# A change to a kernel

A Trainium2 kernel in raw Bass. Each change is traced through the code before it is run; then its result is given, and at the end why.

## The inputs

The reference program's inputs, by name, type and shape:

~~~text
L0_attn_x: float32 [16, 256, 128]
L0_attn_w_qkv: float32 [128, 384]
L0_attn_b_qkv: float32 [384]
L0_attn_w_out: float32 [128, 128]
L0_attn_b_out: float32 [128]
L0_attn_w1_rpe: float32 [1, 32]
L0_attn_b1_rpe: float32 [32]
L0_attn_w2_rpe: float32 [32, 16]
L0_attn_b2_rpe: float32 [16]
L0_ffn_router_weight: float32 [8, 128]
L0_ffn_router_bias: float32 [8]
L0_ffn_gate_up_proj: float32 [8, 128, 512]
L0_ffn_gate_up_bias: float32 [8, 512]
L0_ffn_down_proj: float32 [8, 256, 128]
L0_ffn_down_bias: float32 [8, 128]
L1_attn_qk_w: float32 [128, 256]
L1_attn_qk_b: float32 [256]
L1_attn_v_w: float32 [128, 128]
L1_attn_cproj_w: float32 [128, 128]
L1_attn_resid_gain: float32 [1, 16, 1, 1]
L1_attn_skip_gain: float32 [1, 16, 1, 1]
L1_attn_centre_gain: float32 [1, 16, 1, 1]
L1_ffn_W: float32 [128, 128]
L1_ffn_b: float32 [128]
L1_ffn_V_r: float32 [128, 32]
L1_ffn_C: float32 [128, 32]
~~~

## The kernel

This version passes the check below. Parts that the changes do not touch are left out, as marked.

~~~python
from contextlib import ExitStack
import concourse.bass as bass
from concourse import mybir
ALU = mybir.AluOpType
ACT = mybir.ActivationFunctionType
F32 = mybir.dt.float32
BF16 = mybir.dt.bfloat16
U32 = mybir.dt.uint32
I32 = mybir.dt.int32
AX = mybir.AxisListType
P = 128
B, T, D = 16, 256, 128
# ... lines 13 to 15 left out
E, I = 8, 256
# ... lines 17 to 44 left out
class Step:
# ... lines 46 to 51 left out
    def has(self, d=0):
        return 0 <= self.k + d < self.count
    def buf(self, d=0):
        return (self.k + d) % self.period
class Shared:
    pass
def build(nc, x_in, w_qkv, b_qkv, w_out, b_out, w1_rpe, b1_rpe, w2_rpe, b2_rpe, router_w, router_b,
          gu_w, gu_b, down_w, down_b, qk_w, qk_b, v_w, cproj_w, resid, skip, centre, f_w, f_b, f_v, f_c,
          consts, rel, out):
    with ExitStack() as ctx:
# ... lines 62 to 72 left out
        v.ps = ctx.enter_context(nc.psum_tensor("ps", [P, 8, 512], F32))
        v.x = sb("x", [P, NT, D])
        v.rows = sb("rows", [P, NT, D + 2])
        v.gate = v.rows[:, :, 0:D]
        v.xnT = sb("xnT", [P, NT * P])
        v.probs = sb("probs", [P, 8, 1024])
        v.qs = sb("qs", [P, 3, H, T], BF16)
        v.ks = sb("ks", [P, 3, H, T], BF16)
# ... lines 81 to 84 left out
        v.cst = sb("cst", [P, C_ALL])
        v.eyeb = sb("eyeb", [P, P], BF16)
        v.maskA = sb("maskA", [P, P], BF16)
        v.maskB = sb("maskB", [P, P], BF16)
# ... lines 89 to 111 left out
        v.mres = sb("mres", [P, H, 2])
        v.m3 = sb("m3", [P, PARTS, H, 2], BF16)
        v.mT = sb("mT", [PARTS * 2 * H, P], BF16)
        v.rden = sb("rden", [P, T])
        v.on = sb("on", [P, T])
        v.yt = sb("yt", [P, T])
        v.stat = sb("stat", [P, 4, NT])
        v.zrow = sb("zrow", [PARTS, T], BF16)
        v.eps = sb("eps", [P, 1])
        v.wgu = v.qs[:, 1:3].rearrange("p b h t -> p (b h t)").bitcast(F32).rearrange("p (e n) -> p e n", e=E)
        v.wdn = v.ks[:, 1].rearrange("p h t -> p (h t)").bitcast(F32).rearrange("p (e c n) -> p e c n", e=E, c=2)
        v.biases = v.tabA[:].rearrange("p h u -> p (h u)")[:, 0:BIASES * P]
        v.w_load, v.b_zero, v.b_load = sem("ex_weights"), sem("ex_bias_zero"), sem("ex_biases")
        v.squares = v.probs[:, 6:8, :].rearrange("p a b -> p (a b)").rearrange("p (t d) -> p t d", d=D)
        v.vcen = v.tabA[:, 0:6, 0:256].bitcast(F32).rearrange("p (b c) n -> p b c n", c=2)
        v.scratch = v.probs[:, 0:6, :].rearrange("p a b -> p (a b)")
        v.bias_f = nc.dram_tensor("bias_f", (H, REL), F32, kind="Internal")
        v.bias_r = nc.dram_tensor("bias_r", (H, REL), BF16, kind="Internal")
        v.parts_d = nc.dram_tensor("parts_d", (3, 2, PARTS, P, T), BF16, kind="Internal")
        v.bias3_d = nc.dram_tensor("bias3_d", (PARTS, BIASES, P), BF16, kind="Internal")
        v.slots_in = nc.dram_tensor("slots_in", (SLOT_TILES * P, D + 2), F32, kind="Internal")
        v.mixed = nc.dram_tensor("mixed", (SPARE + TOPK * B * T, D), F32, kind="Internal")
        v.max_d = nc.dram_tensor("max_d", (3, PARTS, H, 2, P), BF16, kind="Internal")
        setup(nc, v)
        attention(nc, v, 0)
        experts(nc, v)
        middle(nc, v)
        attention(nc, v, 1)
def setup(nc, v):
    sem = v.sem
    ps, cst, x, gate, xnT, stat = v.ps, v.cst, v.x, v.gate, v.xnT, v.stat
    at = [0]
    def take(n, rows=P):
        at[0] += n
        assert at[0] <= v.scratch.shape[1]
        return v.scratch[0:rows, at[0] - n:at[0]]
    hid, relb = take(2 * REL, RPE + 1), take(2 * REL, RPE)
    w2, w2p, rpc = take(H, RPE + 1), take(H, RPE + 1), take(2, RPE)
    bfw, brv = take(REL, H), take(REL // 2, H).bitcast(BF16)
    wqkv, wqk = take(3 * P), take(2 * P)
    rows = take(6 * P, 1).rearrange("p (a b) -> p a b", b=P)
    rowsp = take(6 * P, 1).rearrange("p (a b) -> p a b", b=P)
    gains = take(3 * H).rearrange("p (a h) -> p a h", h=H)
    bor, bvb, fw = take(P, 1), take(P), take(P)
    fv, fc, fvT, fcT, rw = take(RANK), take(RANK), take(P, RANK), take(P, RANK), take(P, E)
    flipb = take(P // 2).bitcast(BF16)
    zero = take(D + 2)
    braw = v.qkf[0:BIASES, 0, 0:P]
    b3 = v.qk3[0:BIASES, 0, :, 0:P]
    ones128 = fw
    rt = v.scratch[:, 0:7 * NT * E].rearrange("p (k t e) -> p k t e", k=7, e=E)
    small = v.scratch[:, 7 * NT * E:7 * NT * E + 4 * NT + 3 * E]
    eye = cst[:, C_EYE:C_EYE + P]
    flip = cst[:, C_FLIP:C_FLIP + P]
    tabs = (v.tabA[:].rearrange("p h u -> p (h u)"), v.tabB[:].rearrange("p h u -> p (h u)"))
    NB = H * TAB // 512
    c_load = sem("su_consts")
    x_load = [sem("su_x0"), sem("su_x1")]
    r_load = sem("su_rpe")
    w_load = sem("su_weights")
    copied = sem("su_copied")
# ... lines 173 to 189 left out
    with nc.Block() as block:
        def small_weights(dve):
# ... lines 192 to 199 left out
            nc.vector.tensor_copy(bvb, v.cols[:, 2:3].broadcast_to([P, P])).then_inc(small_cp, 1)
# ... lines 201 to 204 left out
        def routing(dve, meanwhile):
# ... lines 206 to 208 left out
            rank = cst[:, C_RANK:C_RANK + E].unsqueeze(1).broadcast_to([P, NT, E])
# ... lines 210 to 214 left out
            def wide(a):
                return a.unsqueeze(2).broadcast_to([P, NT, E])
# ... lines 217 to 223 left out
            step(nc.vector.tensor_tensor(L, ps[:, 7, 0:NT * E].rearrange("p (t e) -> p t e", e=E),
                                         v.rb[:].unsqueeze(1).broadcast_to([P, NT, E]), ALU.add))
# ... lines 226 to 238 left out
            step(nc.vector.tensor_tensor(more, cnt.unsqueeze(2).broadcast_to([P, E, NT]),
                                         cst[:, C_TILES:C_TILES + NT].unsqueeze(1).broadcast_to([P, E, NT]), ALU.is_gt))
# ... lines 241 to 245 left out
            step(nc.vector.scalar_tensor_tensor(run, tiles.unsqueeze(1).broadcast_to([P, NT, E]), float(P), run,
                                                ALU.mult, ALU.add))
            for k, hot in enumerate((one1, one2)):
# ... lines 249 to 251 left out
                step(nc.vector.tensor_scalar(v.rowid[:, k, :], cst[:, C_ROWS:C_SPARE], float(k * B * T), None, ALU.add))
            own = one1.rearrange("p t e -> p (t e)")[0:1, 0:SLOT_TILES]
            step(nc.vector.tensor_scalar(own, cst[0:1, C_TILES + NT:C_ROWS], ends[0:1, 0:1], None, ALU.is_ge))
            for e in range(1, E - 1):
                step(nc.vector.scalar_tensor_tensor(own, cst[0:1, C_TILES + NT:C_ROWS], ends[0:1, e:e + 1], own,
# ... lines 257 to 263 left out
        def _(sp):
# ... lines 265 to 267 left out
            sp.dma_start(cst[:, :], v.consts[:, :]).then_inc(c_load, 16)
# ... lines 269 to 310 left out
            sp.dma_start(v.slots_in[:, :].rearrange("(t p) d -> p t d", p=P),
                         zero.unsqueeze(1).broadcast_to([P, SLOT_TILES, D + 2])).then_inc(eb_load, 16)
            sp.wait_ge(eb_load, 80)
        @block.gpsimd
        def _(pool):
            nc.gpsimd.memset(v.zrow[:], 0.0).then_inc(zeroed, 1)
            for buf in range(3):
                nc.gpsimd.memset(v.qs[:, buf].bitcast(F32), 0.0).then_inc(zeroed, 1)
                nc.gpsimd.memset(v.ks[:, buf].bitcast(F32), 0.0).then_inc(zeroed, 1)
# ... lines 320 to 325 left out
            nc.gpsimd.memset(v.ks[32:64].rearrange("p b h t -> p (b h t)").bitcast(F32), PAIR_OF_ONES).then_inc(zeroed, 1)
        @block.vector
        def _(dve):
# ... lines 329 to 341 left out
            nc.vector.tensor_copy(v.eyeb[:], eye).then_inc(copied, 1)
            nc.vector.tensor_copy(v.maskA[:], cst[:, C_MA:C_MA + P]).then_inc(copied, 1)
            nc.vector.tensor_copy(v.maskB[:], cst[:, C_MB:C_MB + P]).then_inc(copied, 1)
# ... lines 345 to 359 left out
            nc.vector.tensor_copy(rowsp[:, 5, :].rearrange("p (h d) -> p h d", d=HD),
                                  gains[0:1, 0, :].unsqueeze(2).broadcast_to([1, H, HD])).then_inc(copied, 1)
            nc.vector.tensor_copy(v.wv0[:], wqkv[:, 2 * P:3 * P]).then_inc(copied, 1)
            vw = v.wv1[:, 0, :].rearrange("p (h d) -> p h d", d=HD)
            nc.vector.tensor_tensor(v.wvs[:].rearrange("p (h d) -> p h d", d=HD), vw,
                                    gains[:, 1, :].unsqueeze(2).broadcast_to([P, H, HD]), ALU.mult).then_inc(copied, 1)
            nc.vector.scalar_tensor_tensor(v.wv1[:, 1, :].rearrange("p (h d) -> p h d", d=HD), vw, -1.0,
                                           gains[:, 2, :].unsqueeze(2).broadcast_to([P, H, HD]),
# ... lines 368 to 377 left out
        def _(act):
            act.wait_ge(router_mm, 1)
            nc.scalar.activation(v.rwT[:], ps[:, 3, 0:E], ACT.Copy).then_inc(router_cp, 1)
            def transposed(groups):
                for g in groups:
                    act.wait_ge(tr, g + 1)
                    nc.scalar.activation(xnT[:, 512 * g:512 * g + 512], ps[:, 4 + g % 2, :], ACT.Copy).then_inc(trc, 1)
# ... lines 385 to 401 left out
        def _(pe):
# ... lines 403 to 415 left out
            for g in range(G + 1):
                if g < G:
# ... lines 418 to 420 left out
                    for c in range(4):
                        mm = nc.tensor.transpose(ps[:, 4 + g % 2, P * c:P * c + P], gate[:, 4 * g + c, :], eye)
                    mm.then_inc(tr, 1)
                if g >= 1:
                    pe.wait_ge(trc, g)
                    for t in range(4 * g - 4, 4 * g):
                        mm = nc.tensor.matmul(ps[:, 7, E * t:E * t + E], xnT[:, P * t:P * t + P], v.rwT[:],
                                              start=(t == 0), stop=True, skip_group_check=True)
                    mm.then_inc(lg, 1)
# ... lines 430 to 434 left out
            for k in range(2 * NB):
# ... lines 436 to 442 left out
                if k == NB - 1:
# ... lines 444 to 447 left out
                    nc.tensor.matmul(ps[:, 0, 0:NT * E], cst[:, C_BEFORE:C_BEFORE + P], both, start=True, stop=True)
# ... lines 449 to 451 left out
def layernorm_vector(nc, dve, v, ln, sq, rs, x_load, half):
    a = slice(16 * half, 16 * half + 16)
    xh, gh = v.x[:, a, :], v.gate[:, a, :]
    s, var, r, m = (v.stat[:, k, a] for k in range(4))
# ... lines 456 to 461 left out
    nc.vector.tensor_tensor(gh, xh, m.unsqueeze(2).broadcast_to([P, 16, D]), ALU.subtract).then_inc(ln, 1)
# ... lines 463 to 467 left out
    nc.vector.tensor_tensor(gh, gh, r.unsqueeze(2).broadcast_to([P, 16, D]), ALU.mult).then_inc(ln, 1)
def layernorm_square(nc, act, v, ln, sq, half):
    act.wait_ge(ln, 6 * half + 4)
    nc.scalar.activation(v.squares, v.gate[:, 16 * half:16 * half + 16, :], ACT.Square).then_inc(sq, 1)
def layernorm_root(nc, act, v, ln, rs, half):
    a = slice(16 * half, 16 * half + 16)
    act.wait_ge(ln, 6 * half + 5)
    nc.scalar.activation(v.stat[:, 2, a], v.stat[:, 1, a], ACT.Sqrt, bias=v.eps[:, 0:1], scale=1.0 / D).then_inc(rs, 1)
# ... lines 476 to 483 left out
def experts(nc, v):
    sem = v.sem
    ps, cst, wgu, wdn, biases = v.ps, v.cst, v.wgu, v.wdn, v.biases
    eye = cst[:, C_EYE:C_EYE + P]
    at = [0]
    def take(n):
        at[0] += n
        return v.probs[:].rearrange("p a b -> p (a b)")[:, at[0] - n:at[0]]
# ... lines 492 to 511 left out
    with nc.Block() as block:
        @block.sync
        def _(sp):
            def body(s):
                if s.has(1):
                    b = s.buf(1)
# ... lines 518 to 523 left out
        def _(pe):
# ... lines 525 to 530 left out
            def body(s):
                if s.has():
                    e = expert(s, 0)
                if s.has(1):
                    b = s.buf(1)
# ... lines 536 to 539 left out
                if s.has():
                    b = s.buf() % 2
# ... lines 542 to 550 left out
                if s.has(-2):
                    b = s.buf(-2) % 2
# ... lines 553 to 555 left out
                    for c in range(2):
                        mm = nc.tensor.transpose(ps[:, 4 + b, P * c:P * c + P], ac[:, b, P * c:P * c + P], eye)
                    mm.then_inc(a_full, 1)
                if s.has(-3):
                    b = s.buf(-3) % 2
# ... lines 561 to 571 left out
        def _(act):
            def body(s):
                if s.has(1):
                    b = s.buf(1) % 2
# ... lines 576 to 579 left out
                if s.has(-2):
                    b = s.buf(-2) % 2
# ... lines 582 to 585 left out
                if s.has():
                    b = s.buf() % 2
# ... lines 588 to 593 left out
        def _(dve):
            def body(s):
                if s.has():
                    b = s.buf() % 2
# ... lines 598 to 604 left out
                if s.has(-1):
                    b = s.buf(-1) % 2
# ... lines 607 to 612 left out
                if s.has(-3):
                    dve.wait_ge(dn_full, s.n(-3) + 1)
                    if s.has(-7):
                        dve.wait_ge(y_store[s.buf(-7) % 4], 16 * (2 * s.turn(-7) + s.buf(-7) // 4 + 1))
                    b = s.buf(-3)
                    nc.vector.tensor_tensor(rows[:, b:b + 1], xg[:, b, D:D + 1], cst[:, C_SPARE + b:C_SPARE + b + 1], ALU.max
# ... lines 619 to 623 left out
        def _(pool):
            def body(s):
                if s.has(-4):
                    pool.wait_ge(y_evac, 2 * (s.n(-4) + 1))
                if s.has():
                    b = s.buf() % 2
# ... lines 630 to 633 left out
                if s.has(-4):
                    b = s.buf(-4)
# ... lines 636 to 640 left out
def middle(nc, v):
    sem = v.sem
    ps, gate, x, xnT, cst, stat = v.ps, v.gate, v.x, v.xnT, v.cst, v.stat
    eye = cst[:, C_EYE:C_EYE + P]
# ... lines 645 to 660 left out
    with nc.Block() as block:
# ... lines 662 to 671 left out
        def _(pool):
            for g in range(G + 1):
                if g in (5, 6):
                    nc.gpsimd.memset(v.qs[:, g - 4].bitcast(F32), 0.0).then_inc(cleared, 1)
                if g == 7:
                    nc.gpsimd.memset(v.ks[:, 1].bitcast(F32), 0.0).then_inc(cleared, 1)
# ... lines 678 to 687 left out
            nc.gpsimd.memset(v.ks[32:64, 1].bitcast(F32), PAIR_OF_ONES).then_inc(cleared, 1)
        @block.vector
        def _(dve):
            def residual(g):
# ... lines 692 to 694 left out
                nc.vector.tensor_tensor(z, z, tiles(gate, g), ALU.mult).then_inc(res, 1)
# ... lines 696 to 698 left out
                nc.vector.tensor_reduce(stat[:, 0, 4 * g:4 * g + 4], tiles(x, g), AX.X, ALU.add).then_inc(res, 1)
                dve.wait_ge(res, n + 3)
                nc.vector.tensor_scalar(stat[:, 3, 4 * g:4 * g + 4], stat[:, 0, 4 * g:4 * g + 4], 1.0 / D, None, ALU.mult
                                        ).then_inc(res, 1)
                dve.wait_ge(res, n + 4)
                nc.vector.tensor_tensor(tiles(gate, g), tiles(x, g),
                                        stat[:, 3, 4 * g:4 * g + 4].unsqueeze(2).broadcast_to([P, 4, D]), ALU.subtract
                                        ).then_inc(res, 1)
            def variance(g):
                dve.wait_ge(sqd, g + 1)
                nc.vector.tensor_reduce(stat[:, 1, 4 * g:4 * g + 4], four(sqr[:, g % 2]), AX.X, ALU.add).then_inc(var, 1)
            def normalise(g):
                r = stat[:, 2, 4 * g:4 * g + 4]
# ... lines 712 to 714 left out
                nc.vector.tensor_tensor(tiles(gate, g), tiles(gate, g), r.unsqueeze(2).broadcast_to([P, 4, D]), ALU.mult
                                        ).then_inc(nrm, 1)
            def silu(g):
                dve.wait_ge(s2, g + 1)
                nc.vector.tensor_tensor(tiles(gate, g), four(ps[:, 4 + g % 4, :]), tiles(gate, g), ALU.mult).then_inc(gd, 1)
# ... lines 720 to 724 left out
        def _(act):
# ... lines 726 to 730 left out
            def square(g):
# ... lines 732 to 734 left out
                nc.scalar.activation(four(sqr[:, g % 2]), tiles(gate, g), ACT.Square).then_inc(sqd, 1)
            def root(g):
                if g % 2:
                    act.wait_ge(var, g + 1)
                    nc.scalar.activation(stat[:, 2, 4 * g - 4:4 * g + 4], stat[:, 1, 4 * g - 4:4 * g + 4], ACT.Sqrt,
                                         bias=v.eps[:, 0:1], scale=1.0 / D).then_inc(sqt, 1)
            def transposed(g):
                act.wait_ge(tr, g + 1)
                nc.scalar.activation(xnT[:, 512 * g:512 * g + 512], ps[:, g % 4, :], ACT.Copy).then_inc(trc, 1)
            def ffn_sigmoid(g):
                act.wait_ge(fm, g + 1)
                nc.scalar.activation(tiles(gate, g), four(ps[:, 4 + g % 4, :]), ACT.Sigmoid).then_inc(s2, 1)
# ... lines 747 to 751 left out
        def _(pe):
            for g in range(G):
# ... lines 754 to 756 left out
                for c in range(4):
                    mm = nc.tensor.transpose(ps[:, g % 4, P * c:P * c + P], gate[:, 4 * g + c, :], eye)
                mm.then_inc(tr, 1)
# ... lines 760 to 762 left out
                nc.tensor.matmul(ps[:, 4 + g % 4, :], v.onesb[:], fb.unsqueeze(1).broadcast_to([P, 4, D]),
                                 start=True, stop=False, skip_group_check=True)
                for c in range(4):
                    t = 4 * g + c
                    o = ps[:, 4 + g % 4, D * c:D * c + D]
                    mm = nc.tensor.matmul(o, xnT[:, P * t:P * t + P], v.feff[:], start=False, stop=True,
                                          skip_group_check=True)
                mm.then_inc(fm, 1)
class Units:
# ... lines 772 to 779 left out
    def slot(self, k, pos):
        return (len(self.order) * k + pos) % 3
    def before(self, k, pos):
        n = len(self.order) * k + pos - 3
# ... lines 784 to 790 left out
def attention(nc, v, layer):
    U = Units(8 if layer == 0 else 6)
    NU = U.count
    ps, x, gate, xnT, probs, qs, ks = v.ps, v.x, v.gate, v.xnT, v.probs, v.qs, v.ks
    cst, vpad, onespad, cols, xb, vcen = v.cst, v.vpad, v.onespad, v.cols, v.xb, v.vcen
    qkf, qkr, qk3, mx, mres, m3, mT = v.qkf, v.qkr, v.qk3, v.mx, v.mres, v.m3, v.mT
    rden, on, yt, eyeb, maskA, maskB = v.rden, v.on, v.yt, v.eyeb, v.maskA, v.maskB
    wqk, wo = (v.wqk0, v.wo0) if layer == 0 else (v.wqk1, v.wo1)
    bq, bk = (0, 1) if layer == 0 else (3, 4)
    ring = ps[:, 0:6, :].rearrange("p (s b) n -> p s (b n)", s=3)
    od = ps[:, 6, :]
    misc = ps[:, 7, :]
    def sem(name):
        return v.sem(f"l{layer}_{name}")
    full = {"A": sem("a_full"), "B": sem("b_full")}
    used = {"A": sem("a_used"), "B": sem("b_used")}
    exp_done = sem("exp_done") if layer == 0 else used["B"]
    pv_done = sem("pv_done")
    if layer:
        added = sem("added")
        sum_done = sem("sum_done")
    qk_full, v_full = sem("qk_full"), sem("v_full")
    y_full, mt_full = sem("y_full"), sem("mt_full")
    qk_evac, v_evac = sem("qk_evac"), sem("v_evac")
    y_evac, mt_evac = sem("y_evac"), sem("mt_evac")
    s1_done, r1_done, s2_done, s3_done = sem("s1"), sem("r1"), sem("s2"), sem("s3")
    xb_done = sem("xb")
    max_parts = sem("max_parts")
    rd_done, on_done = sem("rd"), sem("on")
    part_st = [sem(f"part_st{i}") for i in range(3)]
    stack_ld = [sem(f"stack_ld{i}") for i in range(3)]
    max_st = [sem(f"max_st{i}") for i in range(3)]
    max_ld = [sem(f"max_ld{i}") for i in range(3)]
    if layer == 0:
        sorted_in = sem("sorted_in")
        labelled = sem("labelled")
    else:
        e_full, e_evac = sem("e_full"), sem("e_evac")
        fin_done = sem("fin")
        out_st = [sem(f"out_st{i}") for i in range(3)]
    STACK_DMAS = 7
    GROUPS = 4
    LOOP = 3
    MISC = ["QK", "V", "E", "Y", "M"] if layer else ["QK", "V", "Y", "M"]
    LAG = {"QK": 1, "V": 0, "E": -2, "Y": -2, "M": 0}
    EVAC = {"QK": qk_evac, "V": v_evac, "Y": y_evac, "M": mt_evac}
    if layer:
        EVAC["E"] = e_evac
    COUNT = {"QK": 2, "V": 3 if layer else 2, "E": 1, "Y": 1, "M": 1}
    def misc_free(eng, s, use):
        at = MISC.index(use)
        for back in range(0, -3, -1):
            for m in reversed(MISC[:at] if back == 0 else MISC):
                if s.has(back + LAG[m]):
                    eng.wait_ge(EVAC[m], COUNT[m] * (s.n(back + LAG[m]) + 1))
                    return
    def heads_of(kind, j):
        if layer == 0:
            return range(4 * (j // 2), 4 * (j // 2) + 4), j % 2, T
        if j < 4:
            return range(4 * j, 4 * j + 4), (1 if kind == "A" else 0), T
        return range(8 * (j - 4), 8 * (j - 4) + 8), (0 if kind == "A" else 1), P
    def emit(eng, body):
        pipeline(eng, body, -1, LOOP, 4, B + 1, 3, B)
    with nc.Block() as block:
        @block.sync
        def _(sp):
            def ahead(*counts):
                return [c if isinstance(c, int) else sp.snap(sp.to_reg(c)) for c in counts]
            def stacks(s):
                b = s.buf(1)
                made, stored, scored = ahead(s.n(1) + 1, 16 * (s.turn(1) + 1), NU * (s.n(-2) + 1))
# ... lines 863 to 868 left out
                for row, n in ((0, 3), (3, 2), (5, 1)):
                    sp.dma_start(qs[8 * row:8 * (row + n), b], part[0, 0:8 * n]).then_inc(stack_ld[b], 16)
                for row, c, n in ((0, 0, 3), (3, 1, 2), (5, 2, 1)):
                    sp.dma_start(ks[8 * row:8 * (row + n), b],
                                 part[1, 8 * c:8 * c + 8].unsqueeze(0).broadcast_to([n, HD, H, T])).then_inc(stack_ld[b], 16)
                sp.dma_start(qs[QROWS:QROWS + PARTS, b], v.zrow[:].unsqueeze(1).broadcast_to([PARTS, H, T])
                             ).then_inc(stack_ld[b], 16)
            def maxima(s):
                b = s.buf()
# ... lines 878 to 882 left out
                sp.dma_start(qs[QROWS:QROWS + PARTS, b], v.max_d[b].rearrange("c h t p -> c h (t p)")).then_inc(max_ld[b], 16)
# ... lines 884 to 889 left out
            if layer == 0:
# ... lines 891 to 897 left out
            for b in range(3):
                uses = len(range(b, B, 3))
                sp.wait_ge(max_ld[b], 16 * uses)
                if layer:
# ... lines 902 to 914 left out
        def _(pool):
            if layer == 0:
                for k in range(TOPK):
                    if k:
                        pool.wait_ge(sorted_in, 16 * NT)
                    nc.gpsimd.tensor_copy(v.rows[:, :, D:D + 1], v.rowid[:, k].unsqueeze(2)).then_inc(labelled, 1)
                    nc.gpsimd.tensor_copy(v.rows[:, :, D + 1:D + 2], v.wt[:, k].unsqueeze(2)).then_inc(labelled, 1)
                    pool.wait_ge(labelled, 2 * (k + 1))
                    for t in range(NT):
                        nc.gpsimd.indirect_dma_start(v.slots_in[:, :],
                                                     bass.IndirectOffsetOnAxis(ap=v.place[:, k, t:t + 1], axis=0),
                                                     v.rows[:, t, :], None).then_inc(sorted_in, 16)
                pool.wait_ge(sorted_in, 16 * TOPK * NT)
            def body(s):
                if layer and s.has(-2):
                    for g in range(GROUPS):
                        add_tiles(pool, s, g)
                if s.has(1) and (layer or s.k >= LOOP):
                    rest_one(pool, nc.gpsimd, s)
                    rest_two(pool, nc.gpsimd, s)
            emit(pool, body)
        @block.vector
        def _(dve):
            def maximum(s, j, slot):
                heads, t, w = heads_of("A", j)
                dve.wait_ge(full["A"], NU * s.n() + j + 1)
                nc.vector.tensor_reduce(mx[:, s.buf(), t, heads[0]:heads[-1] + 1],
                                        ring[:, slot].rearrange("p (h n) -> p h n", n=w), AX.X, ALU.max
                                        ).then_inc(used["A"], 1)
            def add_bias(s, j, slot):
                heads, c, _ = heads_of("B", j)
                off = P * (1 - c)
                dve.wait_ge(full["B"], NU * s.n(-1) + j + 1)
                if s.has(-2):
                    dve.wait_ge(pv_done, NU * s.n(-2) + j + 1)
                nc.vector.tensor_tensor(probs[:, j, :].rearrange("p (h n) -> p h n", n=T),
                                        ring[:, slot].rearrange("p (h n) -> p h n", n=T),
                                        v.tabB[:, heads[0]:heads[0] + 4, off:off + T], ALU.add).then_inc(used["B"], 1)
            def divide(s):
                b = s.buf(-2)
                if layer == 0:
                    dve.wait_ge(pv_done, NU * (s.n(-2) + 1))
                else:
                    dve.wait_ge(sum_done, GROUPS * (s.n(-2) + 1))
                nc.vector.reciprocal(rden[:], od[:, T:2 * T]).then_inc(rd_done, 1)
                dve.wait_ge(rd_done, s.n(-2) + 1)
                if s.has(-3):
                    dve.wait_ge(y_full, s.n(-3) + 1)
                if layer == 0:
                    nc.vector.tensor_tensor(on[:], od[:, 0:T], rden[:], ALU.mult).then_inc(on_done, 1)
                else:
                    nc.vector.scalar_tensor_tensor(on[:], od[:, 0:T], cols[:, 5:6], rden[:], ALU.mult, ALU.mult
                                                   ).then_inc(on_done, 1)
            def add_shape(s):
                b = s.buf(-2)
                dve.wait_ge(e_full, s.n(-2) + 1)
                dve.wait_ge(on_done, s.n(-2) + 1)
                nc.vector.tensor_tensor(on[:], misc[:, 0:T], on[:], ALU.add).then_inc(e_evac, 1)
            def maximum_parts(s):
                m = mx[:, s.buf()].rearrange("p t h -> p h t")
                n = 4 * s.n()
                dve.wait_ge(used["A"], NU * (s.n() + 1))
                if s.has(-1):
                    dve.wait_ge(mt_full, s.n(-1) + 1)
                nc.vector.tensor_scalar(m3[:, 0], m, -1.0, None, ALU.mult).then_inc(max_parts, 1)
                dve.wait_ge(max_parts, n + 1)
                nc.vector.scalar_tensor_tensor(mres[:], m, -1.0, m3[:, 0], ALU.mult, ALU.subtract).then_inc(max_parts, 1)
                dve.wait_ge(max_parts, n + 2)
                nc.vector.tensor_copy(m3[:, 1], mres[:]).then_inc(max_parts, 1)
                dve.wait_ge(max_parts, n + 3)
                nc.vector.tensor_tensor(m3[:, 2], mres[:], m3[:, 1], ALU.subtract).then_inc(max_parts, 1)
            def project(s):
                y = yt[:].rearrange("p (c d) -> p c d", c=2)
                o = misc[:, 0:T].rearrange("p (c d) -> p c d", c=2)
                dve.wait_ge(y_full, s.n(-2) + 1)
                g = gate[:, bass.ds(s.n(-2) * 2, 2), :]
                if layer == 0:
                    if s.k == 2:
                        dve.wait_ge(sorted_in, 16 * TOPK * NT)
                    nc.vector.tensor_tensor(g, o, v.bo[:].unsqueeze(1).broadcast_to([P, 2, D]), ALU.add).then_inc(y_evac, 1)
                else:
                    xt = x[:, bass.ds(s.n(-2) * 2, 2), :]
                    if s.has(-3):
                        dve.wait_ge(out_st[s.buf(-3)], 16 * (s.turn(-3) + 1))
                    nc.vector.tensor_tensor(y, o, g, ALU.mult).then_inc(y_evac, 1)
                    dve.wait_ge(y_evac, s.n(-2) + 1)
                    nc.vector.tensor_tensor(y, xt, y, ALU.add).then_inc(fin_done, 1)
            def body(s):
                if layer == 0 and s.k == 0:
                    rest_one(dve, nc.vector, s)
                    rest_two(dve, nc.vector, s)
                if layer == 0 and s.has(-2):
                    divide(s)
                for pos, (kind, j) in enumerate(U.order):
                    if U.exists(s.k, kind):
                        (maximum if kind == "A" else add_bias if layer == 0 else lambda *a: None)(s, j, U.slot(s.k, pos))
                    if kind == "A" and j == NU - 1 and s.has():
                        maximum_parts(s)
                    if layer and pos == 3 and s.has(-2):
                        divide(s)
                    if layer and pos == 5 and s.has(-2):
                        add_shape(s)
                    if layer == 0 and s.has(1):
                        if pos == 1 and s.k < LOOP and s.k != 0:
                            rest_one(dve, nc.vector, s)
                        if pos == 4 and s.k < LOOP and s.k != 0:
                            rest_two(dve, nc.vector, s)
                    if pos == 7 and s.has(-2):
                        project(s)
                if layer == 0 and s.k == B:
                    dve.wait_ge(full["A"], NU * B)
                    nc.vector.memset(v.biases.bitcast(F32), 0.0).then_inc(v.b_zero, 1)
            emit(dve, body)
        @block.scalar
        def _(act):
            def parts_one(s):
                b = s.buf(1)
                act.wait_ge(qk_full, s.n(1) + 1)
                if s.has():
                    act.wait_ge(s3_done, s.n() + 1)
                nc.scalar.activation(qkf[:, 0], misc[:, 0:T], ACT.Identity, bias=cols[:, bq:bq + 1], scale=QSCALE
                                     ).then_inc(qk_evac, 1)
                nc.scalar.activation(qkf[:, 1], misc[:, T:2 * T], ACT.Identity, bias=cols[:, bk:bk + 1]
                                     ).then_inc(qk_evac, 1)
                act.wait_ge(qk_evac, 2 * (s.n(1) + 1))
                if s.has():
                    act.wait_ge(part_st[s.buf()], 16 * (s.turn() + 1))
                nc.scalar.activation(qk3[:, :, 0, :], qkf[:], ACT.Copy).then_inc(s1_done, 1)
            def parts_two(s):
                act.wait_ge(r1_done, s.n(1) + 1)
                nc.scalar.activation(qk3[:, :, 1, :], qkr[:], ACT.Copy).then_inc(s2_done, 1)
            def values(s):
                b = s.buf()
                act.wait_ge(v_full, s.n() + 1)
                if s.has(-3):
                    act.wait_ge(pv_done, NU * (s.n(-3) + 1))
                w = P if layer == 0 else 2 * P
                pv = misc[:, 0:2 * w].rearrange("p (c a n) -> p c a n", c=2, n=P)
                dst = vpad[:, b].rearrange("p c (i w) -> p c i w", w=40)
                for c in range(2):
                    nc.scalar.activation(dst[:, 4 * c:4 * c + 4, :, 0:HD],
                                               pv[:, c, 0, :].rearrange("p (q i d) -> p q i d", q=4, i=4), ACT.Copy
                                         ).then_inc(v_evac, 1)
                if layer:
                    if s.has(-3):
                        act.wait_ge(e_full, s.n(-3) + 1)
                    nc.scalar.activation(vcen[:, b], pv[:, :, 1, :], ACT.Copy).then_inc(v_evac, 1)
            def max_rows(s):
                b = s.buf()
                act.wait_ge(mt_full, s.n() + 1)
                if s.has(-1):
                    act.wait_ge(max_st[s.buf(-1)], 16 * (s.turn(-1) + 1))
                nc.scalar.activation(mT[:], misc[0:PARTS * 2 * H, 0:P // 2].bitcast(BF16), ACT.Copy).then_inc(mt_evac, 1)
            def exponential(s, j, slot):
                if layer == 0:
                    act.wait_ge(used["B"], NU * s.n(-1) + j + 1)
                    nc.scalar.activation(probs[:, j, :], probs[:, j, :], ACT.Exp).then_inc(exp_done, 1)
                else:
                    act.wait_ge(full["B"], NU * s.n(-1) + j + 1)
                    if s.has(-2):
                        act.wait_ge(sum_done, GROUPS * s.n(-2) + (j + 1 if j < 4 else 2 * (j - 4) + 2))
                    nc.scalar.activation(probs[:, j, :], ring[:, slot], ACT.Exp).then_inc(exp_done, 1)
            def store(s):
                b = s.buf(-2)
                act.wait_ge(fin_done, s.n(-2) + 1)
                act.dma_start(v.out[bass.ds(s.n(-2), 1)].rearrange("b (c p) d -> p (b c) d", p=P),
                             yt[:].rearrange("p (c d) -> p c d", c=2)).then_inc(out_st[b], 16)
            def body(s):
                if s.has():
                    if s.has(-1):
                        act.wait_ge(v_full, s.n(-1) + 1)
                    nc.scalar.activation(xb[:], xnT[:, bass.ds(s.n() * T, T)], ACT.Copy).then_inc(xb_done, 1)
                if s.k == 0:
                    parts_one(s)
                    parts_two(s)
                for pos, (kind, j) in enumerate(U.order):
                    if kind == "B" and U.exists(s.k, kind):
                        exponential(s, j, U.slot(s.k, pos))
                    if pos == 1 and s.has(1) and s.k != 0:
                        parts_one(s)
                    if pos == 4 and s.has(1) and s.k != 0:
                        parts_two(s)
                    if pos == 4 and s.has():
                        values(s)
                if layer and s.has(-2):
                    store(s)
                if s.has():
                    max_rows(s)
            emit(act, body)
        @block.tensor
        def _(pe):
            def batch_tokens(s, d):
                return xnT[:, bass.ds(s.n(d) * T, T)]
            def slot_free(s, pos):
                former = U.before(s.k, pos)
                if former:
                    kind, j, back = former
                    pe.wait_ge(used[kind], NU * s.n(back - (kind == "B")) + j + 1)
            def first_pass(s, pos, j):
                b, o = s.buf(), ring[:, U.slot(s.k, pos)]
                heads, t, w = heads_of("A", j)
                if j == 0:
                    pe.wait_ge(stack_ld[b], 16 * STACK_DMAS * (s.turn() + 1))
                slot_free(s, pos)
                for n, h in enumerate(heads):
                    last = n == len(heads) - 1
                    q = qs[:, b, h, P * t:P * t + P]
                    at = o[:, w * n:w * n + w]
                    if layer == 0:
                        if n % 2 == 0:
                            off = P * (1 - t)
                            nc.tensor.matmul(o[:, T * n:T * n + 2 * T], eyeb[:], v.tabA[:, h:h + 2, off:off + T],
                                             start=True, stop=False, skip_group_check=True)
                        mm = nc.tensor.matmul(at, q, ks[:, b, h, :], start=False, stop=True, skip_group_check=True)
                    elif w == T:
                        nc.tensor.matmul(at, q, ks[:, b, h, :], start=(n % 2 == 0), stop=False, skip_group_check=True)
                        mm = nc.tensor.matmul(at[:, P:T], eyeb[:], maskA[:], start=False, stop=True, skip_group_check=True)
                    else:
                        if n % 4 == 0:
                            nc.tensor.matmul(o[:, P * n:P * n + 4 * P], eyeb[:], maskA[:].unsqueeze(1).broadcast_to([P, 4, P]),
                                             start=True, stop=False, skip_group_check=True)
                        mm = nc.tensor.matmul(at, q, ks[:, b, h, 0:P], start=False, stop=True, skip_group_check=True)
                    if last:
                        mm.then_inc(full["A"], 1)
            def second_pass(s, pos, j):
                b, o = s.buf(-1), ring[:, U.slot(s.k, pos)]
                heads, c, w = heads_of("B", j)
                if j == 0:
                    pe.wait_ge(max_ld[b], 16 * (s.turn(-1) + 1))
                slot_free(s, pos)
                for n, h in enumerate(heads):
                    k = ks[:, b, h, P * c:P * c + P]
                    at = o[:, w * n:w * n + w]
                    if layer == 0:
                        mm = nc.tensor.matmul(at, k, qs[:, b, h, :], start=(n % 2 == 0), stop=True, skip_group_check=True)
                    elif w == T:
                        nc.tensor.matmul(at, k, qs[:, b, h, :], start=(n % 2 == 0), stop=False, skip_group_check=True)
                        mm = nc.tensor.matmul(at[:, 0:P], eyeb[:], maskB[:], start=False, stop=True, skip_group_check=True)
                    else:
                        if n % 4 == 0:
                            nc.tensor.matmul(o[:, P * n:P * n + 4 * P], eyeb[:], maskB[:].unsqueeze(1).broadcast_to([P, 4, P]),
                                             start=True, stop=False, skip_group_check=True)
                        mm = nc.tensor.matmul(at, k, qs[:, b, h, P:T], start=False, stop=True, skip_group_check=True)
                    if n == len(heads) - 1:
                        mm.then_inc(full["B"], 1)
            def values(s, d, j):
                b = s.buf(d)
                heads, c, w = heads_of("B", j)
                if j == 0:
                    pe.wait_ge(v_evac, COUNT["V"] * (s.n(d) + 1))
                    if s.has(d - 1):
                        pe.wait_ge(on_done, s.n(d - 1) + 1)
                pe.wait_ge(exp_done, NU * s.n(d) + j + 1)
                t0 = 0 if w == T else P
                for what in range(2 if layer == 0 else 1):
                    for n, h in enumerate(heads):
                        i, q = h // 4, h % 4
                        lhs = vpad[:, b, 4 * c + q, 32 * i:32 * i + 32] if what == 0 else onespad[:, i, :]
                        mm = nc.tensor.matmul(od[32 * q:32 * q + 32, T * what + t0:T * what + T], lhs,
                                              probs[:, j, w * n:w * n + w], start=(j == 0 and what == 0 and i == 0),
                                              stop=(j == NU - 1), skip_group_check=True)
                mm.then_inc(pv_done, 1)
            def sums(s, g):
                pe.wait_ge(added, GROUPS * s.n(-2) + g + 1)
                for q in range(4):
                    mm = nc.tensor.matmul(od[32 * q:32 * q + 32, T:2 * T], onespad[:, g, :], probs[:, g, T * q:T * q + T],
                                          start=False, stop=(g == GROUPS - 1), skip_group_check=True)
                mm.then_inc(sum_done, 1)
            def projections(s):
                misc_free(pe, s, "QK")
                for a in range(2):
                    mm = nc.tensor.matmul(misc[:, T * a:T * a + T], wqk[:, a, :], batch_tokens(s, 1), start=True, stop=True)
                mm.then_inc(qk_full, 1)
            def body(s):
                if s.has(-2):
                    values(s, -2, NU - 2)
                    values(s, -2, NU - 1)
                if s.k == 0:
                    projections(s)
                for pos, (kind, j) in enumerate(U.order):
                    if pos == 1 and s.has(1) and s.k != 0:
                        projections(s)
                    if pos == 4 and s.has():
                        misc_free(pe, s, "V")
                        pe.wait_ge(xb_done, s.n() + 1)
                        n = P if layer == 0 else 2 * P
                        w = v.wv0[:] if layer == 0 else v.wv1[:].rearrange("p a n -> p (a n)")
                        for c in range(2):
                            mm = nc.tensor.matmul(misc[:, n * c:n * c + n], xb[:, P * c:P * c + P], w,
                                                  start=True, stop=True)
                        mm.then_inc(v_full, 1)
                    if layer and pos == 5 and s.has(-2):
                        misc_free(pe, s, "E")
                        nc.tensor.matmul(misc[:, 0:T], v.wvs[:], batch_tokens(s, -2), start=True, stop=False,
                                         skip_group_check=True)
                        vc = vcen[:, s.buf(-2)]
                        nc.tensor.matmul(misc[:, 0:T], vc[:, 0], cst[:, C_UT:C_UT + T], start=False, stop=False,
                                         skip_group_check=True)
                        nc.tensor.matmul(misc[:, P:T], vc[:, 1], cst[:, C_UT + T:C_UT + T + P], start=False, stop=True,
                                         skip_group_check=True).then_inc(e_full, 1)
                    if pos == 7 and s.has(-2):
                        misc_free(pe, s, "Y")
                        pe.wait_ge(on_done, s.n(-2) + 1)
                        for c in range(2):
                            mm = nc.tensor.matmul(misc[:, D * c:D * c + D], on[:, P * c:P * c + P], wo[:],
                                                  start=True, stop=True)
                        mm.then_inc(y_full, 1)
                    if U.exists(s.k, kind):
                        (first_pass if kind == "A" else second_pass)(s, pos, j)
                    if kind == "B" and j >= 2 and s.has(-1):
                        values(s, -1, j - 2)
                    if layer and pos in (1, 2) and s.has(-2):
                        sums(s, 2 * pos - 2)
                        sums(s, 2 * pos - 1)
                if s.has():
                    misc_free(pe, s, "M")
                    pe.wait_ge(max_parts, 4 * (s.n() + 1))
                    nc.tensor.transpose(misc[0:PARTS * 2 * H, 0:P // 2].bitcast(BF16),
                                        m3[:].rearrange("p c h t -> p (c h t)"), eyeb[:]).then_inc(mt_full, 1)
            emit(pe, body)
_INS = ['L0_attn_x', 'L0_attn_w_qkv', 'L0_attn_b_qkv', 'L0_attn_w_out', 'L0_attn_b_out', 'L0_attn_w1_rpe',
        'L0_attn_b1_rpe', 'L0_attn_w2_rpe', 'L0_attn_b2_rpe', 'L0_ffn_router_weight', 'L0_ffn_router_bias',
        'L0_ffn_gate_up_proj', 'L0_ffn_gate_up_bias', 'L0_ffn_down_proj', 'L0_ffn_down_bias', 'L1_attn_qk_w',
        'L1_attn_qk_b', 'L1_attn_v_w', 'L1_attn_cproj_w', 'L1_attn_resid_gain', 'L1_attn_skip_gain',
        'L1_attn_centre_gain', 'L1_ffn_W', 'L1_ffn_b', 'L1_ffn_V_r', 'L1_ffn_C']
def _constants():
    import numpy as np
    c = np.zeros((P, C_ALL), np.float32)
    p = np.arange(P)[:, None]
    n = np.arange(P)[None, :]
    t = np.arange(T)[None, :]
# ... lines 1246 to 1279 left out
~~~

## The check

Each version is built for the chip and then run in the instruction-level simulator with its race detector on. The run must end, and the outputs must be finite and agree with the reference within bounds. A version can fail by a data race, a semaphore race, a deadlock, NaN or inf, wrong values, a read of memory that it has not written, or a refusal by the build. The simulator fills memory that was never written with NaN and refuses most reads of bytes that still belong to an earlier tile. The race detector takes semaphore waits and drains, with what follows from them, as order. Queue order serves between TensorE's matmuls and transposes, except in the row-tile case below; on another engine it does not order a compute instruction's write after an earlier compute instruction's read, whatever the distance. It also counts as data races, when nothing orders them, two engines on one PSUM bank and 32-partition quadrant, reads included; two matmuls from different row tiles of one tiling mode into one bank and quadrant; and two Pool instructions in which different Q7 cores both read or both write the same 16 partitions, the cores being counted from each operand's start partition. A wait on an engine's compute instruction covers its earlier compute instructions. Most reads of SBUF or PSUM bytes last written under another tensor's name are refused, padding included.

## Change 1, to the kernel above

~~~diff
--- before.py
+++ after.py
@@ -1094,7 +1094,7 @@
                         parts_one(s)
                     if pos == 4 and s.has(1) and s.k != 0:
                         parts_two(s)
-                    if pos == 4 and s.has():
+                    if pos == 6 and s.has():
                         values(s)
                 if layer and s.has(-2):
                     store(s)
@@ -1194,7 +1194,7 @@
                 for pos, (kind, j) in enumerate(U.order):
                     if pos == 1 and s.has(1) and s.k != 0:
                         projections(s)
-                    if pos == 4 and s.has():
+                    if pos == 6 and s.has():
                         misc_free(pe, s, "V")
                         pe.wait_ge(xb_done, s.n() + 1)
                         n = P if layer == 0 else 2 * P
~~~

### Trace

1. The hunks.
 - Hunk 1 (ACT `body`): the call `values(s)` moves from `pos == 4` to `pos == 6`. It reads bank 7 (`misc`), writes `vpad` and, in layer 1, `vcen`, waits on `v_full` and increments `v_evac` (2 per batch in layer 0, 3 in layer 1).
 - Hunk 2 (PE `body`): the V projection moves from `pos == 4` to `pos == 6`. It calls `misc_free(pe, s, "V")`, waits on `xb_done`, writes bank 7 and increments `v_full`. Both hunks apply to both layers.

2. Hunk 1, the new place in ACT's stream. At position 6 `exponential` comes first if that position is a B, then `values`. Could ACT at that exponential wait on something that needs `v_evac`? It needs `used["B"]` (layer 0) or `full["B"]` (layer 1) from the second pass at position 6. PE issues V before that pass and does not wait for V's evacuation there; `slot_free` waits on a ring slot three positions back. The pass's `values(s, -1, j - 2)` waits on `exp_done` for j-2 of an earlier position, and on `v_evac` for the previous batch. This closes without a cycle.

3. `xb` under the later V. ACT writes `xb` at the head of a step after `act.wait_ge(v_full, s.n(-1) + 1)`. For k=1 that is `v_full >= 1`, incremented by V of k=0, whose last matmul reads `xb`. The write stays ordered after the read, and `xb_done` orders the next V after the write. Closed.

4. `vpad` consumers. `values(s, -1, ...)` and `values(s, -2, ...)` on PE run in a later step than the batch's V, and the first of them for a batch, the one with j = 0, waits `v_evac >= COUNT["V"] * (s.n(d) + 1)`. The rewrite of a buffer waits `pv_done >= NU * (s.n(-3) + 1)`. Both still hold.

5. Hunk 2, bank 7 in layer 0, `MISC = ["QK", "V", "Y", "M"]`. Issue order in step k=2 is now QK at 1, V at 6, Y at 7, M at the end, which agrees with the list.
 - V: `MISC[:1]` is QK, lag 1, so it waits `qk_evac >= 2*4 = 8`, the evacuation of batch 3's projections at position 1.
 - Y: reversed `["QK", "V"]` gives V, so it waits `v_evac >= 2*3 = 6`. V of batch 2 was issued at position 6 and ACT evacuates it at position 6, so this is met.
 - M waits `y_evac >= 1`.
 - At k=15 there is no batch 16, so V falls back to M of k=14. At k=16 no V runs, and Y's search goes to M of k=15.
 The PSUM rule of the Trainium skill, that two engines must not touch one bank and quadrant together, is kept by these waits. Layer 0 closes.

6. Bank 7 in layer 1, `MISC = ["QK", "V", "E", "Y", "M"]`. Issue order in a step is now QK at 1, E at 5, V at 6, Y at 7. The list still places V before E. Does E wait on a V that has not been issued?
 At k=0 and k=1 `s.has(-2)` is false, so E does not run. V runs at position 6 each time, and `v_evac` reaches 3, then 6.
 At k=2, position 5, `s.has(-2)` is true and PE calls `misc_free(pe, s, "E")`. Here `at = 2`, `back = 0`, and `reversed(["QK", "V"])` starts with V. `LAG["V"]` is 0 and `s.has(0)` is true, so the instruction is `pe.wait_ge(v_evac, 3 * (2 + 1))`, that is 9.

7. Who can raise `l1_v_evac` from 6 to 9? Only ACT's `values` for batch 2, which begins `act.wait_ge(v_full, s.n() + 1)`, that is 3. `v_full` stands at 2. Its third increment is on the V matmul of k=2, at position 6, behind the blocked wait in PE's own instruction stream. PE waits for ACT and ACT waits for PE.
 Could a matmul pass the wait? The skill's page on the tensor engine has matmuls start and complete in program order; only weight loads are pulled ahead. So the V matmul cannot overtake, and the cycle is certain on every schedule.

8. The remaining place: Y in layer 1 would wait on `e_evac` rather than on V, since reversed `["QK", "V", "E"]` begins with E. V at position 6 would wait on `qk_evac` only, so E's contents in bank 7 might be overwritten before `add_shape` reads them. Those accesses lie behind the blocked wait wherever both E and V run, so they are not reached.

9. Weighing. Layer 0 runs through with every bank 7 hand-over ordered. Layer 1 stops at its third step on PE's wait for `v_evac >= 9`, independent of timing. The possible bank 7 race between V and `add_shape` comes later and is masked. The forecast is a deadlock.

Verdict before the run: it deadlocks (chance of passing: 2 in 100).

### Result

The version deadlocked.

~~~text
DeadlockException: Deadlock detected!
simulate(): machine quiescent with 35 timeline(s) still parked — deadlock:
  core 0 I-5695: parked on SemWait { wait: SyncWait { sync_type: semaphore, id: 225, ant_name: Some("l1_mt_evac"), wait_mode: sem_ge_imm, wait_value: Some(3), wait_reg: None }, receive_overhead_ns: 0 }
  core 0 I-5873: parked on SemWait { wait: SyncWait { sync_type: semaphore, id: 215, ant_name: Some("l1_pv_done"), wait_mode: sem_ge_reg, wait_value: None, wait_reg: Some("Pool_tmp_5870") }, receive_overhead_ns: 35 }
  core 0 I-6014: parked on SemWait { wait: SyncWait { sync_type: semaphore, id: 246, ant_name: Some("l1_e_full"), wait_mode: sem_ge_imm, wait_value: Some(1), wait_reg: None }, receive_overhead_ns: 11 }
  core 0 I-6402: parked on SemWait { wait: SyncWait { sync_type: semaphore, id: 212, ant_name: Some("l1_b_full"), wait_mode: sem_ge_imm, wait_value: Some(8), wait_reg: None }, receive_overhead_ns: 4 }
  core 0 I-7047: parked on SemWait { wait: SyncWait { sync_type: semaphore, id: 223, ant_name: Some("l1_v_evac"), wait_mode: sem_ge_imm, wait_value: Some(9), wait_reg: None }, receive_overhead_ns: 29 }
[cut]
~~~

## Trying a fix

Steps 6 and 7 found this: the last printed line, `l1_v_evac` at least 9, is PE's `misc_free` wait before E in step k=2. The list `MISC` of layer 1 must follow the new issue order, QK, E, V, Y, M, which also closes step 8's overwrite.

~~~diff
--- before.py
+++ after.py
@@ -832,5 +832,5 @@
     GROUPS = 4
     LOOP = 3
-    MISC = ["QK", "V", "E", "Y", "M"] if layer else ["QK", "V", "Y", "M"]
+    MISC = ["QK", "E", "V", "Y", "M"] if layer else ["QK", "V", "Y", "M"]
     LAG = {"QK": 1, "V": 0, "E": -2, "Y": -2, "M": 0}
     EVAC = {"QK": qk_evac, "V": v_evac, "Y": y_evac, "M": mt_evac}
~~~

E now waits on `qk_evac`, V on `e_evac`, and Y on `v_evac`, or on `e_evac` once V has ended. `add_shape` needs only E and earlier work, so V's wait closes. Y still reads `on` after `add_shape`, through V's wait, or through its own on `e_evac` once V has ended. The `vcen` data of E is covered by the earlier wait in PE's `values`. The left-out unit order and the peeled steps remain the risk, but it is small. Chance of passing: 91 in 100.

The patched version passed the check.

The run confirms that the patched version passes in the simulator, layer 0 with the later V included; it was not run on a chip. The patch cures the fault and keeps the whole move. V now follows `add_shape`, an order that their shared bank needs. "E now waits on `qk_evac`" fails from k=15 on, where E falls back to M, then Y; "V on `e_evac`" holds from k=2 on. The left-out unit order was only named as a risk.

## Why change 1 failed

The rule comes from the code: `misc_free` assumes that list order equals issue order. Before the change V at position 4 preceded E at position 5, so E's wait named work already issued.

A chip would likely hang as well (not run): the hang page of the Trainium skill names unsatisfiable semaphore waits as a cause, and its page on the tensor engine keeps matmuls in program order.

The trace in hindsight. The forecast was right, and by the true cause. Steps 6 and 7 decided it.

Step 2 is false for layer 1 in "This closes without a cycle": from k=2 on, a second pass at position 5 or 6 sits behind E's wait for `v_evac` in PE's stream, so an `exponential` there does need `v_evac`. The message shows ACT held in one, on `l1_b_full`.

Step 8 is false in "would wait on `qk_evac` only": at k=15 `s.has(1)` fails, and V falls back to `mt_evac` at 15. Its possible race between V and `add_shape` was not run by itself. In the patched version V waits on `e_evac` wherever E runs before it in the step.

Step 9 is false in "its third step": `emit` passes -1 as the start, and batch 0's projections need k=-1, so k=2 is the fourth step. The definition of `pipeline` is left out.

Step 5's closing of layer 0 is borne out by the patched version, which leaves the change in layer 0 as it was and passed.

To carry over. When a block that shares a PSUM bank moves to another pipeline position, compare the new issue order with the order list from which the bank's waits are derived, for each layer separately. A wait on an evacuation whose producer now comes later on the same queue is a certain deadlock.
